# A change to a kernel

A Trainium2 kernel in raw Bass. Each change is traced through the code before it is run; then its result is given, and at the end why.

## The kernel

This version passes the check below. Parts that the changes do not touch are left out, as marked.

~~~python
from contextlib import ExitStack
import concourse.bass as bass
from concourse import mybir
ALU = mybir.AluOpType
ACT = mybir.ActivationFunctionType
DT = mybir.dt
F32, F32R, F16, BF16 = DT.float32, DT.float32r, DT.float16, DT.bfloat16
I32, U32, U8 = DT.int32, DT.uint32, DT.uint8
AX_X = mybir.AxisListType.X
P = 128
T = 32
D = 256
# ... lines 13 to 26 left out
ZP = 14
ZB = 4
READ = 8
# ... lines 30 to 81 left out
def moments(dve, chain, st, mean, var, a):
    chain.post(dve.tensor_tensor(mean, st[:, :, 1], st[:, :, 4], ALU.add))
    chain.post(dve.tensor_tensor(a, st[:, :, 1], st[:, :, 4], ALU.subtract))
# ... lines 85 to 149 left out
def attend0(nc, sem, PS, X1, ident, ident16, rowmask, place, prob, W12, W3H, W3L, w12_raw, wsc, blk_exp, blk_row,
            blk_inv, z_rows, xd, ctd, gate, mask, w12, w3):
    st = ExitStack()
    with st:
# ... lines 154 to 156 left out
        ones16 = sb("ones16", [P, P], F16)
        lower16 = sb("lower16", [P, P], F16)
        tri = sb("tri", [P, P])
        gT = sb("gate_T", [P, DC, E])
        mf = sb("mask_in", [P, T], U8)
        rev_e = sb("rev_expert", [P, E])
        exp_e = sb("expert_id", [P, E + 1])
        exp_base = sb("region_row", [P, E + 1])
        put_at = sb("places_in_regions", [P, T, 2], U32)
        tail_row = sb("tail_row", [P, E], I32)
        edge_t = sb("edges", [P, T])
        blk_j = sb("block_id", [P, NB])
        cT = sb("c_T", [P, Q, DC * P])
        work = sb("work", [P, 7 * D + 2 * E])
        y, z, zT = (work[:, 2 * D * n:2 * D * (n + 1)].rearrange("p (u d) -> p u d", u=2) for n in range(3))
        sm = work[:, 6 * D:7 * D].rearrange("p (u s) -> p u s", u=2)
        zp = sb("z_parts", [P, ZP, 2 * D], F16)
        stt = sb("moments_in", [P, 2 * T, 6])
        msum, mdif, var, rst, tmp, nsc, nbi, unit = (sb(n, [P, 2 * T]) for n in (
            "mean_sums", "mean_gaps", "vars", "rstds", "tmps", "norm_scales", "norm_biases", "units"))
        ss = sb("square_sums", [P, 2 * E])
        tot = sb("total", [P, E])
        ti = sb("exponent", [P, E], I32)
        tj = sb("exponent_inv", [P, E], I32)
        winv = sb("w12_unscale", [P, E])
        LG = sb("logits", [P, 8, E])
        first = sb("first", [P, T, E], F16)
        second = sb("second", [P, T, E], F16)
        both = sb("both", [P, T, E], F16)
        a1 = sb("route_work1", [P, 8, E])
        a2 = sb("route_work2", [P, 8, E])
        a3 = sb("route_work3", [P, 8, E])
        a4 = sb("route_work4", [P, 8, E])
        m1, m2, c1, c2 = (sb(n, [P, T]) for n in ("max1", "max2", "code1", "code2"))
        pos = sb("places", [P, T, 2])
        sizes = [E * T, NB * (E + 1), NB * (E + 1), NB, NB, T, T, T, E, E, E, E + 1]
        over, hot, hot2, be, br, dl, e2, r2, n_e, nblk, bend, shift = (
            work[:, sum(sizes[:n]):sum(sizes[:n + 1])] for n in range(len(sizes)))
        moved = over.rearrange("p (t e) -> p t e", e=E)
        over = over.rearrange("p (e t) -> p e t", e=E)
        gone = nsc[:, 0:T]
        hot, hot2 = (a.rearrange("p (j e) -> p j e", e=E + 1) for a in (hot, hot2))
        zeros = cT[:, 0, :].bitcast(F16)
        x_in = [sem(f"x_in{g}") for g in range(NQ)]
        c_in = [sem("c_in0"), sem("c_in1")]
        w12_in = [sem(f"w12_in{e}") for e in range(E)]
        w3_in0, w3_in = sem("w3_in0"), sem("w3_in")
        g_in, m_in = sem("gate_in"), sem("mask_in")
        ones_made, made, set_up = sem("ones_made"), sem("constants_made"), sem("set_up")
        x_stat, y_made, norms_made = sem("x_stat"), sem("y_made"), sem("norms_made")
        sc_made, sm_made, qp_made, x1_made, x1_stat = (sem(n) for n in (
            "scores_made", "scores_masked", "qproj_made", "x1_made", "x1_stat"))
        z_made, zh_made, zl_made, zt_made, zt_kept, lg_made = (sem(n) for n in (
            "z_made", "z_high_made", "z_low_made", "zt_made", "zt_kept", "logits_made"))
        picked, ranked, put, tables = sem("picked"), sem("ranked"), sem("places_put"), sem("block_tables")
        scattered = [sem(f"z_scattered{k}") for k in range(ZP)]
        zeros_made, tails = sem("zeros_made"), sem("tails_zeroed")
        gap, exped = sem("gap_ready"), sem("gap_exped")
        squared, totalled, scaled = sem("w12_squared"), sem("w12_totalled"), sem("w12_scaled")
        w_high, w3_high, w_low = sem("w12_high"), sem("w3_high"), sem("w_low")
        SCALE = 9
        SET_UP = 9
        NORM = 17
        PICK, PUT = 13, 6
        batches = ((0, 4, None, None), (4, 8, None, None), (8, 16, None, None), (16, 20, 0, 4), (20, 26, 4, 10),
                   (26, 32, 10, 16), (32, 32, 16, 22), (32, 32, 22, 28), (32, 32, 28, 32))
        batch_step = {1: 1, 2: 4, 3: 6, 4: 12, 5: 18, 6: 24, 7: 30, 8: 34}
        spans, col_x, col_z, batch_x, batch_z = [], {}, {}, {}, {}
        n = 0
        for b, (x0, x1, z0, z1) in enumerate(batches):
            lo = n
            for t in range(x0, x1):
                col_x[t], batch_x[t], n = n, b, n + 1
            for t in range(z0 or 0, z1 or 0):
                col_z[t], batch_z[t], n = n, b, n + 1
            spans.append((lo, n))
        x_stat_step = {0: (4, 8), 1: (8, 10), 2: (10, 13), 3: (13, 16), 4: (16, 18), 5: (18, 20)}
        x_stat_step.update({t - 14: (t, t + 1) for t in range(20, T)})
        z_step = {t: t + 7 if t < 4 else t + 9 for t in range(T)}
        z_tile = {s: t for t, s in z_step.items()}
# ... lines 237 to 242 stand in the diff
            return X1[:, t, :]
        def raw12(e):
            return raw_w12(W12, w12_raw, e)
        def part12(e, part):
            return part_w12(W12, e, part)
        with nc.Block() as block:
            @block.sync
            def _(sp):
                def load_x(g):
                    sp.dma_start(X1[:, Q * g:Q * g + Q, :], xd[:, Q * g:Q * g + Q, :]).then_inc(x_in[g], 16)
                def load_c(h):
                    after(sp, sc_made, 2 * h - 2)
                    u = h % 2
                    sp.dma_start(cT[:, 2 * u:2 * u + 2, :], ctd[:, 2 * h:2 * h + 2, :]).then_inc(c_in[u], 16)
                def load_w12(e):
                    sp.dma_start(raw12(e), w12[:, e, :]).then_inc(w12_in[e], 16)
                def load_w3(e):
                    sp.dma_start(W3L[:, e, :, :].bitcast(F32), w3[:, e, :, :]).then_inc(w3_in if e else w3_in0, 16)
                sp.dma_start(gT[:, :, :], gate).then_inc(g_in, 16)
                sp.dma_start(mf[:, :], mask).then_inc(m_in, 16)
                load_x(0)
                load_c(0)
                load_c(1)
                for g in range(1, 4):
                    load_x(g)
                for s in range(T):
                    if s % 2 == 0 and s // 2 + 2 < T // 2:
                        load_c(s // 2 + 2)
                    if s in (2, 3, 4, 5):
                        load_x(s + 2)
                    if 4 <= s < 4 + 2 * E:
                        (load_w3 if s % 2 else load_w12)(s // 2 - 2)
                sp.wait_ge(zeros_made, 1)
                sp.dma_start(z_rows[SPARE:, :].rearrange("(n p) d -> p n d", p=P),
                             zeros.unsqueeze(1).broadcast_to([P, E - 1, 2 * D])).then_inc(tails, 16)
                sp.wait_ge(tables, 2)
                _, tail = nc.values_load_multi_w_load_instructions(
                    tail_row[0:1, :], engines=(mybir.EngineType.SP,), min_val=0, max_val=SPARE - P,
                    skip_runtime_bounds_check_because="a region's first row and its count of rows, at most the number of rows")
                for e in range(E):
                    sp.dma_start(z_rows[bass.ds(tail[e], P), :], zeros).then_inc(tails, 16)
                sp.wait_ge(tails, 16 * (E + 1))
                for e in range(E):
                    sp.wait_ge(w12_in[e], 16)
                sp.wait_ge(w3_in, 16 * (E - 1))
            @block.gpsimd
            def _(pool):
                pool.memset(ones[:, :], 1.0).then_inc(ones_made, 1)
                pool.memset(ident[:, :], 0.0).then_inc(ones_made, 1)
                pool.wait_ge(ones_made, 2)
                pool.affine_select(out=tri[:, :], in_=ones[:, :], compare_op=ALU.is_ge, fill=0.0,
                                   base=0, pattern=[[1, P]], channel_multiplier=-1).then_inc(made, 1)
                pool.affine_select(out=ident[:, :], in_=ident[:, :], compare_op=ALU.not_equal, fill=1.0,
                                   base=0, pattern=[[-1, P]], channel_multiplier=1).then_inc(made, 1)
                pool.wait_ge(made, 2)
                pool.tensor_copy(ident16[:, :], ident[:, :]).then_inc(made, 1)
                pool.tensor_copy(ones16[:, :], ones[:, :]).then_inc(made, 1)
                pool.affine_select(out=lower16[:, :], in_=ones[:, :], compare_op=ALU.is_gt, fill=0.0,
                                   base=0, pattern=[[1, P]], channel_multiplier=-1).then_inc(made, 1)
                def iota(ap, pattern, base):
                    pool.iota(ap, pattern, base=base, channel_multiplier=0,
                              allow_small_or_imprecise_dtypes=True).then_inc(made, 1)
                iota(rev_e[:, :], [[-1, E]], E)
                iota(exp_e[:, :], [[1, E + 1]], 0)
# ... lines 307 to 320 stand in the diff
            def _(act):
                a = nc.scalar
                def square(n):
                    e, half = divmod(n, 2)
                    act.wait_ge(w12_in[e], 16)
                    cols = slice(half * 2 * H, (half + 1) * 2 * H)
                    a.activation(W3H[:, e, :, :].rearrange("p c d -> p (c d)").bitcast(BF16)[:, cols], raw12(e)[:, cols],
                                 ACT.Square, accum_out=ss[:, n:n + 1]).then_inc(squared, 1)
                def high_w12():
                    act.wait_ge(scaled, SCALE)
                    a.activation(part12(0, 0), raw12(0), ACT.Copy, scale=wsc[:, 0:1]).then_inc(w_high, 1)
                def make_y(t):
                    after(act, qp_made, t - 1)
                    act.wait_ge(norms_made, NORM * (batch_x[t] + 1))
                    c = col_x[t]
                    a.activation(y[:, t % 2, :], x_row(t), ACT.Identity, scale=nsc[:, c:c + 1],
                                 bias=nbi[:, c:c + 1]).then_inc(y_made, 1)
                def make_z(t):
                    after(act, zl_made, t - 1)
                    after(act, zt_made, t - 1)
                    act.wait_ge(norms_made, NORM * (batch_z[t] + 1))
                    c = col_z[t]
                    a.activation(z[:, t % 2, :], x_row(t), ACT.Identity, scale=nsc[:, c:c + 1],
                                 bias=nbi[:, c:c + 1]).then_inc(z_made, 1)
                def high_z(t):
                    after(act, scattered[t % ZP], 32 * (t // ZP))
                    act.wait_ge(z_made, t + 1)
                    a.activation(zp[:, t % ZP, 0:D], z[:, t % 2, :], ACT.Copy).then_inc(zh_made, 1)
                def keep_zt(t):
                    after(act, lg_made, t - 1)
                    act.wait_ge(zt_made, t + 1)
                    a.activation(zT[:, t % 2, :], PS[:, 4 + t % 2, 0:D], ACT.Copy).then_inc(zt_kept, 1)
                for s in range(STEPS):
                    if s < T:
                        make_y(s)
                    if s in z_tile:
                        make_z(z_tile[s])
                        high_z(z_tile[s])
                    if s - 1 in z_tile:
                        keep_zt(z_tile[s - 1])
                    if SQUARE0 <= s < SQUARE0 + 2 * E:
                        square(s - SQUARE0)
                    if s == T + 4:
                        high_w12()
                act.wait_ge(gap, 1)
                a.activation(e2, dl, ACT.Exp).then_inc(exped, 1)
            @block.tensor
            def _(pe):
                def scores(t):
                    after(pe, sm_made, t - 1)
                    pe.wait_ge(c_in[t // 2 % 2], 16 * (t // 4) + 16)
                    bank = PS[:, t % 2, 0:P]
                    for c in range(DC):
                        chunk = cT[:, t % Q, c * P:(c + 1) * P]
                        pe.matmul(bank, chunk, chunk, start=(c == 0), stop=False)
                    pe.matmul(bank, ident16[:, :], ident16[:, :], start=False, stop=True).then_inc(sc_made, 1)
                def product(t):
                    after(pe, x1_made, t - 1)
                    pe.wait_ge(sm_made, t + 1)
                    pe.wait_ge(y_made, t + 1)
                    pe.matmul(PS[:, 2 + t % 2, 0:D], sm[:, t % 2, :], y[:, t % 2, :], start=True, stop=True)\
                        .then_inc(qp_made, 1)
                def turn_z(t):
                    after(pe, zt_kept, t - 1)
                    pe.wait_ge(z_made, t + 1)
                    for c in range(DC):
                        mm = pe.transpose(PS[:, 4 + t % 2, c * P:(c + 1) * P], z[:, t % 2, c * P:(c + 1) * P], ident[:, :])
                    mm.then_inc(zt_made, 1)
                def logits(t):
                    r = route_of[t]
                    t0 = ROUTES[r][0]
                    if t == t0 and r:
                        pe.wait_ge(picked, PICK * (r - 1) + 1)
                    pe.wait_ge(zt_kept, t + 1)
                    for c in range(DC):
                        mm = pe.matmul(PS[:, 6, (t - t0) * E:(t - t0 + 1) * E], zT[:, t % 2, c * P:(c + 1) * P],
                                       gT[:, c, :], start=(c == 0), stop=(c == DC - 1))
                    mm.then_inc(lg_made, 1)
                def rank(r):
                    t0, t1 = ROUTES[r]
# ... lines 401 to 414 left out
                for s in range(STEPS):
# ... lines 416 to 419 left out
                    if s - 2 in z_tile:
                        logits(z_tile[s - 2])
                    if s - 1 in z_tile:
                        turn_z(z_tile[s - 1])
# ... lines 424 to 427 left out
                    if s - 5 in last_z:
                        rank(last_z.index(s - 5))
            @block.vector
            def _(dve):
                v = nc.vector
                def x_moments(t):
                    if t % Q == 0:
                        dve.wait_ge(x_in[t // Q], 16)
                    v.bn_stats(stt[:, col_x[t], :], x_row(t)).then_inc(x_stat, 1)
                def mask_scores(t):
                    after(dve, qp_made, t - 1)
                    dve.wait_ge(sc_made, t + 1)
                    v.tensor_tensor(sm[:, t % 2, :], PS[:, t % 2, 0:P], tri[:, :], ALU.mult).then_inc(sm_made, 1)
                def add_product(t):
                    dve.wait_ge(qp_made, t + 1)
                    v.tensor_tensor(x_row(t), PS[:, 2 + t % 2, 0:D], x_row(t), ALU.add).then_inc(x1_made, 1)
                def x1_moments(t):
                    dve.wait_ge(x1_made, t + 1)
                    v.bn_stats(stt[:, col_z[t], :], x_row(t)).then_inc(x1_stat, 1)
                def norms(b):
                    lo, hi = spans[b]
                    x0, x1, z0, z1 = batches[b]
                    if x1 > x0:
                        dve.wait_ge(x_stat, x1)
                    if z1:
                        dve.wait_ge(x1_stat, z1)
                    ch = Chain(dve, norms_made, NORM * b)
                    s_in = stt[:, lo:hi, :]
                    m, g, vr, r, u = (a[:, lo:hi] for a in (msum, mdif, var, rst, tmp))
                    ch.post(v.tensor_tensor(m, s_in[:, :, 1], s_in[:, :, 4], ALU.add))
                    ch.post(v.tensor_tensor(g, s_in[:, :, 1], s_in[:, :, 4], ALU.subtract))
                    ch.post(v.tensor_tensor(vr, s_in[:, :, 2], s_in[:, :, 5], ALU.add))
                    yield
                    ch.join()
                    ch.post(v.tensor_scalar(vr, vr, 1.0 / D, LN_EPS, ALU.mult, ALU.add))
                    ch.post(v.tensor_tensor(g, g, g, ALU.mult))
                    yield
                    ch.join()
                    ch.post(v.scalar_tensor_tensor(out=vr, in0=g, scalar=0.25, in1=vr, op0=ALU.mult, op1=ALU.add))
                    yield
                    ch.join()
                    ch.post(v.tensor_scalar(r.bitcast(I32), vr.bitcast(I32), 1, None, ALU.logical_shift_right))
                    yield
                    ch.join()
                    ch.post(v.tensor_scalar(r.bitcast(I32), r.bitcast(I32), -1, RSQRT_SEED, ALU.mult, ALU.add))
                    yield
                    ch.join()
                    ch.post(v.tensor_tensor(u, r, r, ALU.mult))
                    yield
                    ch.join()
                    ch.post(v.scalar_tensor_tensor(out=u, in0=u, scalar=-0.5, in1=vr, op0=ALU.mult, op1=ALU.mult))
                    yield
                    ch.join()
                    ch.post(v.scalar_tensor_tensor(out=r, in0=u, scalar=1.5, in1=r, op0=ALU.add, op1=ALU.mult))
                    yield
                    ch.join()
                    ch.post(v.tensor_tensor(u, r, r, ALU.mult))
                    yield
                    ch.join()
                    ch.post(v.tensor_tensor(u, u, vr, ALU.mult))
                    yield
                    ch.join()
                    ch.post(v.scalar_tensor_tensor(out=u, in0=u, scalar=-10.0 / 3.0, in1=u, op0=ALU.add, op1=ALU.mult))
                    yield
                    ch.join()
                    ch.post(v.scalar_tensor_tensor(out=r, in0=u, scalar=5.0, in1=r, op0=ALU.add, op1=ALU.mult))
                    yield
                    ch.join()
                    ch.post(v.tensor_tensor(nsc[:, lo:hi], r, unit[:, lo:hi], ALU.mult))
                    yield
                    ch.join()
                    ch.post(v.scalar_tensor_tensor(out=nbi[:, lo:hi], in0=m, scalar=-0.5, in1=nsc[:, lo:hi],
                                                   op0=ALU.mult, op1=ALU.mult))
                    assert ch.n == NORM
                def scale():
                    ch = Chain(dve, scaled, 0)
                    dve.wait_ge(totalled, 1)
                    sums = PS[:, 0, 0:2 * E].rearrange("p (e two) -> p e two", two=2)
                    ch.link(v.tensor_reduce(tot[:, :], sums, AX_X, ALU.add))
                    ch.link(v.tensor_scalar(ti[:, :], tot[:, :].bitcast(I32), 23, None, ALU.logical_shift_right))
                    ch.link(v.tensor_scalar(ti[:, :], ti[:, :], 1, None, ALU.add))
                    ch.link(v.tensor_scalar(ti[:, :], ti[:, :], 1, None, ALU.logical_shift_right))
                    ch.post(v.tensor_scalar(tj[:, :], ti[:, :], 39, None, ALU.add))
                    ch.link(v.tensor_scalar(ti[:, :], ti[:, :], -1, 205, ALU.mult, ALU.add))
                    ch.post(v.tensor_scalar(winv[:, :].bitcast(I32), tj[:, :], 23, None, ALU.logical_shift_left))
# ... lines 513 to 522 stand in the diff
                    v.tensor_copy(W3H[:, 0, :, :], W3L[:, 0, :, :].bitcast(F32)).then_inc(w3_high, 1)
                def low_w():
                    dve.wait_ge(w3_high, 1)
                    v.tensor_tensor(W3L[:, 0, :, :], W3L[:, 0, :, :].bitcast(F32), W3H[:, 0, :, :].bitcast(F32),
                                    ALU.subtract).then_inc(w_low, 1)
                    dve.wait_ge(w_high, 1)
                    v.scalar_tensor_tensor(out=part12(0, 1), in0=raw12(0), scalar=wsc[:, 0:1],
                                           in1=part12(0, 0), op0=ALU.mult, op1=ALU.subtract).then_inc(w_low, 1)
                def choose(r):
                    t0, t1 = ROUTES[r]
                    n = t1 - t0
                    tt = slice(t0, t1)
                    ch = Chain(dve, picked, PICK * r)
                    rev = rev_e[:, :].unsqueeze(1).broadcast_to([P, n, E])
                    def over_e(a):
                        return a[:, tt].unsqueeze(2).broadcast_to([P, n, E])
                    def pick(logits, top, code, one_hot):
                        ch.join()
                        ch.post(v.tensor_reduce(top[:, tt], logits, AX_X, ALU.max))
                        yield
                        ch.join()
                        ch.post(v.tensor_tensor(a1[:, 0:n, :], logits, over_e(top), ALU.is_equal))
                        yield
                        ch.join()
                        ch.post(v.tensor_tensor(a1[:, 0:n, :], a1[:, 0:n, :], rev, ALU.mult))
                        yield
                        ch.join()
                        ch.post(v.tensor_reduce(code[:, tt], a1[:, 0:n, :], AX_X, ALU.max))
                        yield
                        ch.join()
                        ch.post(v.tensor_tensor(one_hot[:, tt, :], rev, over_e(code), ALU.is_equal))
                        yield
                    dve.wait_ge(lg_made, t1)
                    ch.post(v.tensor_copy(LG[:, 0:n, :], PS[:, 6, 0:n * E].rearrange("p (t e) -> p t e", e=E)))
                    yield
                    yield from pick(LG[:, 0:n, :], m1, c1, first)
                    ch.join()
                    ch.post(v.scalar_tensor_tensor(out=a2[:, 0:n, :], in0=first[:, tt, :], scalar=-HUGE,
                                                   in1=LG[:, 0:n, :], op0=ALU.mult, op1=ALU.add))
                    yield
                    yield from pick(a2[:, 0:n, :], m2, c2, second)
                    ch.join()
                    ch.post(v.tensor_tensor(both[:, tt, :], first[:, tt, :], second[:, tt, :], ALU.add))
                    assert ch.n == PICK
                def put_down(r):
                    t0, t1 = ROUTES[r]
                    n = t1 - t0
                    tt = slice(t0, t1)
                    ch = Chain(dve, put, PUT * r)
                    base_e = exp_base[:, 0:E].unsqueeze(1).broadcast_to([P, n, E])
                    dve.wait_ge(ranked, r + 1)
                    ch.link(v.tensor_tensor(a3[:, 0:n, :], PS[:, 7, 0:n * E].rearrange("p (t e) -> p t e", e=E), base_e,
                                            ALU.add))
                    for k, hot_k in enumerate((first, second)):
                        ch.link(v.tensor_tensor(a4[:, 0:n, :], hot_k[:, tt, :], a3[:, 0:n, :], ALU.mult))
                        ch.link(v.tensor_reduce(pos[:, tt, k], a4[:, 0:n, :], AX_X, ALU.add))
                    ch.link(v.tensor_copy(put_at[:, tt, :], pos[:, tt, :]))
                    assert ch.n == PUT
                def block_tables():
                    ch = Chain(dve, tables, 0)
                    last = T - ROUTES[-1][0]
                    ch.link(v.tensor_copy(n_e, PS[:, 7, last * E:(last + 1) * E]))
                    ch.post(v.tensor_tensor(tail_row[:, :], n_e, exp_base[:, 0:E], ALU.add))
                    ch.link(v.tensor_tensor(over, n_e.unsqueeze(2).broadcast_to([P, E, T]),
                                            edge_t[:, :].unsqueeze(1).broadcast_to([P, E, T]), ALU.is_gt))
                    ch.link(v.tensor_reduce(nblk, over, AX_X, ALU.add))
                    ch.link(v.tensor_tensor_scan(bend, ones[:, 0:E], nblk, 0.0, ALU.mult, ALU.add))
                    ch.post(v.tensor_tensor(shift[:, 0:E], nblk, bend, ALU.subtract))
# ... lines 591 to 596 stand in the diff
                    ch.post(v.tensor_scalar(blk_exp[:, :], be, float(E - 1), None, ALU.min))
                    ch.link(v.tensor_tensor(hot, exp_e[:, :].unsqueeze(1).broadcast_to([P, NB, E + 1]),
                                            be.unsqueeze(2).broadcast_to([P, NB, E + 1]), ALU.is_equal))
                    ch.link(v.tensor_tensor(hot2, hot, shift.unsqueeze(1).broadcast_to([P, NB, E + 1]), ALU.mult))
                    ch.link(v.tensor_reduce(br, hot2, AX_X, ALU.add))
                    ch.link(v.scalar_tensor_tensor(out=blk_row[:, :], in0=blk_j[:, :], scalar=float(P), in1=br,
                                                   op0=ALU.mult, op1=ALU.add))
                    ch.link(v.tensor_tensor(hot2[:, :, 0:E], hot[:, :, 0:E],
                                            winv[:, :].unsqueeze(1).broadcast_to([P, NB, E]), ALU.mult))
                    ch.link(v.tensor_reduce(blk_inv[:, :], hot2[:, :, 0:E], AX_X, ALU.add))
                    for k, hot_k in enumerate((first, second)):
                        ch.link(v.tensor_tensor(moved, hot_k[:, :, :], shift[:, 0:E].unsqueeze(1).broadcast_to([P, T, E]),
                                                ALU.mult))
                        ch.link(v.tensor_reduce(gone, moved, AX_X, ALU.add))
                        ch.link(v.tensor_tensor(place[:, :, k], pos[:, :, k], gone, ALU.subtract))
                    dve.wait_ge(exped, 1)
                    ch.link(v.tensor_scalar(r2, e2, 1.0, None, ALU.add))
                    ch.link(v.reciprocal(prob[:, 0, :], r2))
                    ch.link(v.tensor_tensor(prob[:, 1, :], e2, prob[:, 0, :], ALU.mult))
                v.memset(unit[:, :], 0.375).then_inc(set_up, 1)
                dve.wait_ge(set_up, 1)
                for b, (x0, x1, z0, z1) in enumerate(batches):
                    if z1:
                        v.memset(unit[:, col_z[z0]:col_z[z1 - 1] + 1], 0.375 * Z_SCALE).then_inc(set_up, 1)
                dve.wait_ge(g_in, 16)
                v.tensor_scalar(gT[:, :, :], gT[:, :, :], 1.0 / Z_SCALE, None, ALU.mult).then_inc(set_up, 1)
                dve.wait_ge(m_in, 16)
                v.tensor_scalar(rowmask[:, :], mf[:, :], -NEG_BIG, NEG_BIG, ALU.mult, ALU.add).then_inc(set_up, 1)
                dve.wait_ge(set_up, SET_UP)
                for t in range(Q):
                    x_moments(t)
                advance(norms(0), NORM)
                dve.wait_ge(made, 10)
                norm_links = choice_links = iter(())
                for s in range(STEPS):
                    if s in batch_step.values():
                        norm_links = norms([b for b in batch_step if batch_step[b] == s][0])
                    if s - 6 in last_z:
                        put_down(last_z.index(s - 6))
                    if s - 3 in last_z:
                        choice_links = choose(last_z.index(s - 3))
                    if s < T:
                        mask_scores(s)
                    advance(norm_links, 3)
                    advance(choice_links, 3)
                    for t in range(*x_stat_step.get(s, (0, 0))):
                        x_moments(t)
                    advance(norm_links, 2)
                    if 1 <= s <= T:
# ... lines 646 to 653 stand in the diff
                        x1_moments(s - 2)
                    advance(norm_links, NORM)
                    if s - 4 in last_z:
                        advance(choice_links, PICK)
                        if last_z.index(s - 4) == len(ROUTES) - 1:
                            dve.wait_ge(picked, PICK * len(ROUTES))
                            v.tensor_tensor(dl, m2[:, :], m1[:, :], ALU.subtract).then_inc(gap, 1)
                    if s == T:
                        v.memset(cT[:, 0, :], 0.0).then_inc(zeros_made, 1)
                    if s == T + 3:
                        scale()
                    if s == T + 4:
                        high_w3()
                    if s == T + 5:
                        low_w()
                block_tables()
def experts(nc, sem, PS, W12, W3H, W3L, w12_raw, wsc, blk_inv, blk_exp, blk_row, z_rows, y_rows):
    st = ExitStack()
    with st:
        def sb(name, shape, dt=F32):
            return st.enter_context(nc.sbuf_tensor(name, shape, dt))
        zT = sb("z_turned", [P, ZB, 2 * DC, P], F16)
        win = sb("w12_of_block", [P, 2, 2, DC, 2 * H], F16)
        s = sb("silu_T", [P, H])
        g = sb("hidden_T", [P, H])
        gh = sb("hidden_T_high", [P, 2, H], F32R)
        gl = sb("hidden_T_low", [P, 2, H], F32R)
        ye = sb("expert_out", [P, 2, D])
        z_in = [sem(f"z_turned{n}") for n in range(ZB)]
        ye_out = [sem("ye_out0"), sem("ye_out1")]
        h1_made, h2_made, s_made, g_made = (sem("moe_" + n) for n in ("h1", "h2", "silu", "hidden"))
        win_made = sem("moe_w12_of_block")
        gh_made, gl_made, y_made, ye_made = (sem("moe_" + n) for n in ("hidden_high", "hidden_low", "y", "ye"))
        w_ready, w_steps = sem("moe_experts_ready"), sem("moe_w_steps")
        def block_values(eng, table, j, most):
            _, found = nc.values_load_multi_w_load_instructions(
                table[0:1, j:min(j + READ, NB)], engines=(eng,), min_val=0, max_val=most,
                skip_runtime_bounds_check_because="sums of counts that are at most the number of rows or experts")
            return found
        with nc.Block() as block:
            @block.sync
            def _(sp):
                def load(j):
                    after(sp, h2_made, j - ZB + 1)
                    sp.dma_start_transpose(zT[:, j % ZB, :, :], z_rows[bass.ds(rows[j], P), :]).then_inc(z_in[j % ZB], 16)
                def store(j):
                    u = j % 2
                    sp.wait_ge(ye_made, j + 1)
                    sp.dma_start(y_rows[j * P:(j + 1) * P, :], ye[:, u, :]).then_inc(ye_out[u], 16)
                rows = []
                for j in range(NB):
                    if j % READ == 0:
                        rows += block_values(mybir.EngineType.SP, blk_row, j, Z_ROWS - P)
                    load(j)
                    if j >= ZB - 1:
                        store(j - ZB + 1)
                for j in range(NB - ZB + 1, NB):
                    store(j)
                sp.wait_ge(ye_out[0], 16 * (NB // 2 + 1))
                sp.wait_ge(ye_out[1], 16 * (NB // 2))
            @block.gpsimd
            def _(pool):
                def prepare(e):
                    ch = Chain(pool, w_steps, 20 * (e - 1))
                    raw = raw_w12(W12, w12_raw, e)
                    high, low = (part_w12(W12, e, part) for part in range(2))
                    for n in range(4):
                        cols = slice(n * H, (n + 1) * H)
                        ch.link(pool.tensor_scalar(raw[:, cols], raw[:, cols], wsc[:, e:e + 1], None, ALU.mult))
                        ch.link(pool.tensor_copy(high[:, cols], raw[:, cols]))
                        ch.link(pool.tensor_tensor(low[:, cols], raw[:, cols], high[:, cols], ALU.subtract))
                    for c in range(HC):
                        ch.link(pool.tensor_copy(W3H[:, e, c, :], W3L[:, e, c, :].bitcast(F32)))
                        ch.link(pool.tensor_tensor(W3L[:, e, c, :], W3L[:, e, c, :].bitcast(F32),
                                                   W3H[:, e, c, :].bitcast(F32), ALU.subtract))
                    assert ch.n == 20
                    pool.sem_inc(w_ready, 1)
                pool.sem_inc(w_ready, 1)
                for e in range(1, E):
                    prepare(e)
            @block.tensor
            def _(pe):
# ... lines 736 to 741 left out
                def up(j, u):
                    for half, made in ((0, h1_made), (1, h2_made)):
                        for hc in range(HC):
                            at = half * H + hc * P
                            n = 0
                            for c in range(DC):
                                for zp, wp in ((0, 0), (1, 0), (0, 1)):
                                    k = zp * DC + c
# ... lines 750 to 803 left out
            def _(dve):
# ... lines 805 to 819 left out
                def rest_g(j, u):
                    after(dve, y_made, j - 1)
                    dve.wait_ge(gh_made, j + 1)
                    v.tensor_tensor(gl[:, u, :], g[:, :], gh[:, u, :].bitcast(F32), ALU.subtract).then_inc(gl_made, 1)
# ... lines 824 to 837 left out
def attend1(nc, sem, PS, X1, ident, rowmask, prob, place, y_rows, st3, cd, ctd, b3, b2b, b1, b2,
            w1, w2, w1q, w2q, wmean, magic):
    st = ExitStack()
    with st:
# ... lines 842 to 888 left out
        with nc.Block() as block:
# ... lines 890 to 1010 left out
            def _(dve):
# ... lines 1012 to 1093 left out
                v.tensor_tensor(bl[:, :], b1b[:, :], bh[:, :].bitcast(F32), ALU.subtract).then_inc(b3_made, 1)
# ... lines 1095 to 1112 left out
def bitffn(nc, sem, PS, X1, ident, ident16, magic, wmean, w1q, w2q, b3, b2b, st3, od):
    st = ExitStack()
    with st:
# ... lines 1116 to 1155 left out
        with nc.Block() as block:
# ... lines 1157 to 1167 left out
            def _(pool):
                def centre(i, k):
                    apart(pool, t1_made, R * i + (k - (R - 1)))
                    pool.tensor_tensor(d[:, k, :], x_row(i, k), mean[:, at(i, k)].broadcast_to([P, D]), ALU.subtract)\
# ... lines 1172 to 1277 left out
            def _(dve):
# ... lines 1279 to 1292 left out
                def scale_x(i, half):
# ... lines 1294 to 1318 left out
                    ch.post(v.tensor_tensor(ial3[:, :, 2], ial[:, :], ial3[:, :, 0].bitcast(F32), ALU.subtract))
# ... lines 1320 to 1438 left out
~~~

## The check

Each version is built for the chip and then run in the instruction-level simulator with its race detector on. The run must end, and the outputs must be finite and agree with the reference within bounds. A version can fail by a data race, a semaphore race, a deadlock, NaN or inf, wrong values, a read of memory that it has not written, or a refusal by the build. The simulator fills memory that was never written with NaN and refuses most reads of bytes that still belong to an earlier tile.

## Change 1, to the kernel above

~~~diff
--- before.py
+++ after.py
@@ -237,6 +237,7 @@
         ROUTES = ((0, 4), (4, 8), (8, 16), (16, 24), (24, 28), (28, 32))
         route_of = {t: r for r, (t0, t1) in enumerate(ROUTES) for t in range(t0, t1)}
         last_z = [z_step[t1 - 1] for t0, t1 in ROUTES]
+        put_step = {t: last_z[route_of[t]] + 6 + t - ROUTES[route_of[t]][0] for t in range(T)}
         STEPS = last_z[-1] + 8
         SQUARE0 = 9
         def x_row(t):
@@ -307,14 +308,22 @@
                 iota(exp_base[:, :], [[REGION, E + 1]], 0)
                 iota(edge_t[:, :], [[P, T]], 0)
                 iota(blk_j[:, :], [[1, NB]], 0)
+                def low_z(t):
+                    pool.wait_ge(zh_made, t + 1)
+                    pool.tensor_tensor(zp[:, t % ZP, D:2 * D], z[:, t % 2, :], zp[:, t % ZP, 0:D], ALU.subtract)\
+                        .then_inc(zl_made, 1)
                 def scatter(t):
                     pool.wait_ge(put, PUT * (route_of[t] + 1))
                     pool.wait_ge(zl_made, t + 1)
                     for k in range(2):
                         pool.indirect_dma_start(z_rows[:, :], bass.IndirectOffsetOnAxis(ap=put_at[:, t, k:k + 1], axis=0),
                                                 zp[:, t % ZP, :], None).then_inc(scattered[t % ZP], 16)
-                for t in range(T):
-                    scatter(t)
+                for s in range(STEPS + 8):
+                    for t in range(T):
+                        if put_step[t] == s:
+                            scatter(t)
+                    if s - 1 in z_tile:
+                        low_z(z_tile[s - 1])
                 for k in range(ZP):
                     pool.wait_ge(scattered[k], 32 * len(range(k, T, ZP)))
             @block.scalar
@@ -513,10 +522,6 @@
                     ch.link(v.tensor_scalar(wsc[:, :].bitcast(I32), ti[:, :], 23, None, ALU.logical_shift_left))
                     ch.link(v.tensor_copy(tot[:, :], wsc[:, :]))
                     assert ch.n == SCALE
-                def low_z(t):
-                    dve.wait_ge(zh_made, t + 1)
-                    v.tensor_tensor(zp[:, t % ZP, D:2 * D], z[:, t % 2, :], zp[:, t % ZP, 0:D], ALU.subtract)\
-                        .then_inc(zl_made, 1)
                 def high_w3():
                     dve.wait_ge(w3_in0, 16)
                     dve.wait_ge(squared, 2)
@@ -591,6 +596,7 @@
                     ch.link(v.tensor_scalar(shift[:, E:E + 1], bend[:, E - 1:E], -1.0, None, ALU.mult))
                     ch.post(v.scalar_tensor_tensor(out=shift, in0=shift, scalar=float(P), in1=exp_base[:, :],
                                                    op0=ALU.mult, op1=ALU.add))
+                    dve.wait_ge(zl_made, T)
                     ch.link(v.tensor_tensor(hot[:, :, 0:E], blk_j[:, :].unsqueeze(2).broadcast_to([P, NB, E]),
                                             bend.unsqueeze(1).broadcast_to([P, NB, E]), ALU.is_ge))
                     ch.link(v.tensor_reduce(be, hot[:, :, 0:E], AX_X, ALU.add))
@@ -646,8 +652,6 @@
                         add_product(s - 1)
                     advance(norm_links, 2)
                     advance(choice_links, 3)
-                    if s - 1 in z_tile:
-                        low_z(z_tile[s - 1])
                     advance(norm_links, 2)
                     advance(choice_links, 2)
                     if 2 <= s <= T + 1:
~~~

### Trace

1. Hunks in order.
 - `put_step` is a new dict over t, built from `last_z`, `route_of` and `ROUTES`.
 - Pool gains `low_z(t)`: reads `z` and the high half of `zp`, writes the low half, increments `zl_made`. Scatters move into a step loop.
 - The vector `low_z` and its call in the step loop are removed.
 - `block_tables` gains `dve.wait_ge(zl_made, T)` before the first write of `hot`.

2. Numbers. `z_step` is 7..10 for t=0..3 and 13..40 for t=4..31. `last_z` = 10, 16, 24, 32, 36, 40; `STEPS` = 48. `put_step`: t=0..3 at 16..19; 4..7 at 22..25; 8..15 at 30..37; 16..23 at 38..45; 24..27 at 42..45; 28..31 at 46..49. The Pool loop runs s=0..55, so all 32 scatters and all 32 `low_z` calls (steps 8..11 and 14..41) are emitted. Every name used is assigned before the block closures run.

3. Does a scatter precede its own `low_z` in Pool's program? t=0: low at 8, scatter at 16. t=15: 25 and 37. t=31: 41 and 49. The wait `zl_made >= t + 1` is therefore always satisfiable, and it puts the DMA behind the completed Pool write.

4. Can the `zp` ring deadlock? `high_z(t)` waits `scattered[t % ZP]` at `32 * (t // ZP)`, so scatter(t-14) must be issued before Pool blocks in low_z(t). t=14: scatter(0) at 16, low at 24. t=18: scatter(4) at 22, low at 28. t=22: scatter(8) at 30, low at 32. t=29: scatter(15) at 37, low at 39. t=31: scatter(17) at 39, low at 41. ACT reaches high_z(22) at step 31, one step after Pool's step 30. The order holds.

5. Does the wait on `put` close a cycle? Pool at step 16 stops for DVE's put_down(0), the first act of DVE step 16, which needs rank(0) on PE at step 15. PE's turn_z(5) there needs ACT step 14, where make_z(5) needs low_z(3), Pool step 11. At 38, put_down(3) needs PE step 37; turn_z(27) needs ACT step 36, which needs low_z(25) at Pool 35 and scatter(13) at Pool 35. At 42, PE step 41 needs z tile 31 from ACT step 40: low_z(29) at Pool 39, scatter(17) at Pool 39. At 46 all `low_z` calls are past. No edge points forward. Lines 416 to 419 and 401 to 414 are left out; the printed edges form no cycle.

6. At 42..45 scatters 20..23 interleave with 24..27. Their slots are 6..9 and 10..13, all distinct. In slot 0 the order is 0, 14, 28. The next pair on a slot is issued only after `high_z` has seen the earlier multiple of 32, so increments from different pairs cannot satisfy the same wait.

7. `z` reuse: make_z(t) waits `zl_made >= t-1`, so low_z(t-2) has completed its read. low_z(t) waits `zh_made >= t+1`; high_z came after `z_made` and after the slot's scatter finished. That orders both the read of `z` and the write of the low half. In `low_z` each Q7 core handles its own partitions, so the Trainium skill's GPSIMD page warning about consecutive Pool instructions does not bite between two `low_z`, and the scatter, which reads what `low_z` wrote, waits on `zl_made`.

8. Is the Pool operation legal? Inputs are fp32 `z` and fp16 `zp`, output fp16, all in SBUF. There is no PSUM operand, which the Trainium skill's GPSIMD page forbids. The subtraction is the same arithmetic as before.

9. What did the removed DVE wait on `zh_made` protect? In `work`, y is 0..511, z 512..1023, zT 1024..1535, sm 1536..1791. E and NB are not printed; the total 7D+2E fits E=8, NB=71. Then over is 0..255, hot 256..894, hot2 895..1533, be 1534, dl 1676, n_e 1772. `hot` and `hot2` overwrite z. All their writes follow the added wait. Writes before it (n_e, over, nblk, bend, shift) touch only y, sm or the tail, freed by `qp_made` through add_product(31). zT is freed by `lg_made` at 32.

10. `gone` is `nsc[:, 0:T]`, read by ACT in make_z. Its write follows the same wait; `zl_made` = 32 implies `zh_made` and `z_made` = 32, so those reads are done. The other DVE code carries its own waits: add_product on `qp_made`, x1_moments on `x1_made`, the chains on joins, low_w on `w3_high` and `w_high`.

11. Can DVE hang at the new wait? Pool needs step 41, whose preceding scatters need `put` only up to route 3, posted at DVE step 38. It cannot. SP's `tables >= 2` is unaffected by the position of the wait.

12. Weighing: no fault was found. The riskiest new access is Pool's read of `z` against DVE's `hot` write, closed by `dve.wait_ge(zl_made, T)`. The remaining doubt lies in lines left out. The forecast is a pass.

Verdict before the run: it passes the check (chance of passing: 90 in 100).

### Result

The version passed the check. It also gave the right result on a Trainium2 chip.

## Why change 1 passed

A near version failed with a data race:

~~~text
RaceCondition: Single-core race (core 0)
WRITE(work) without proper synchronization with prior op READ(work) which is Pool instruction #86, but this WRITE is only synchronized with Pool instructions through #83.
Prior Instruction I-409 :  PL TensorTensor wait:S[z_high_made]>=31 out=[dt.float16@z_parts_set+1280:[[7168, 128], [1, 256]]] in=[dt.float32@work_set+512:[[1808, 128], [1, 256]], dt.float16@z_parts_set+1024:[[7168, 128], [1, 256]]] op=AluOpType.subtract  update:S[z_low_made]++1
[cut]
~~~

From that version to this one:

~~~diff
--- before.py
+++ after.py
@@ -597,4 +597,5 @@
                     ch.post(v.scalar_tensor_tensor(out=shift, in0=shift, scalar=float(P), in1=exp_base[:, :],
                                                    op0=ALU.mult, op1=ALU.add))
+                    dve.wait_ge(zl_made, T)
                     ch.link(v.tensor_tensor(hot[:, :, 0:E], blk_j[:, :].unsqueeze(2).broadcast_to([P, NB, E]),
                                             bend.unsqueeze(1).broadcast_to([P, NB, E]), ALU.is_ge))
~~~

The fragile place is the memory shared inside `work`. `z` occupies columns 512 to 1023, and `hot` starts at column 256 and overlays it. Before the change the vector engine ran `low_z` itself, so its last reads of `z` stood on the same queue as `block_tables`, behind `dve.wait_ge(zh_made, t + 1)`. The change moves those reads to Pool, and in this kernel a wait on a semaphore has to order them before the vector engine's writes.

`dve.wait_ge(zl_made, T)` supplies it: each `low_z` increments `zl_made` on completion, so 32 means every `low_z` read of `z` has ended.

The near version lacks only that line. Its message names Pool I-409, waiting `z_high_made>=31`, reading `work_set+512` and writing `z_parts_set+1280`. That is `low_z(30)`: 30 % 14 = 2, and 2 · 512 + 256 = 1280. The write was synchronised only through Pool #83, and the read is #86. The message cuts the writing instruction; likely it is the first `hot` write, which stands right after the missing wait. Earlier `over` stays in columns 0 to 255.

The deciding rule, that a write must be ordered after another engine's read, comes from the message. The architecture page likewise says that engines synchronise only through semaphores. The chip run of this version gave the right result; the near version on a chip is not run.

The trace in hindsight. Step 9 decided it: it asked what the removed vector-engine work had protected, laid `hot` over `z`, and closed the overlap with the added wait. Recounting the schedule gives the same values: low_z(31) at Pool step 41, scatter(17) at 39, put_down(3) at vector step 38. 

Step 9 inferred E=8 and NB=71. The row length 1808 in the message confirms E, since 7 · 256 + 2 · 8 = 1808; NB is still not printed. Step 5 left rank's lines and the omitted PE step lines open; the pass settles for the simulator that no deadlock arises there, and the chip run ended correctly as well.

To carry over. When a read of a buffer moves to another engine, find every later write, by any engine, to that buffer or to memory that overlays it, and check that something orders each such write after the moved read, such as a wait on the moved instruction's completion semaphore at a count that covers that read.
